# Attention phase rescheduled: shared-bank steps and value matmuls moved inside each slot's two halves, and the router steps retimed

A Trainium2 kernel in raw Bass, reviewed for correctness before it was run.

## The reference

~~~python
import numpy as np
import jax
import jax.numpy as jnp
def _softmax(x, axis=-1):
    return jax.nn.softmax(x, axis=axis)
def _gelu(x):
    return jax.nn.gelu(x, approximate=True)
def _silu(x):
    return jax.nn.silu(x)
def _sigmoid(x):
    return jax.nn.sigmoid(x)
def _layernorm(x, axis=-1, eps=1e-05):
    m = jnp.mean(x, axis=axis, keepdims=True)
    v = jnp.var(x, axis=axis, keepdims=True)
    return (x - m) / jnp.sqrt(v + eps)
def _scatter_add(tgt, idx, src, axis=0):
    return tgt.at[idx].add(src)
def _segment_sum(src, seg, n):
    return jax.ops.segment_sum(src, seg, n)
kernel_name = 'mk_adaln_d1_jaxref_r8_867e32'
def setup_inputs(seed: int=0):
    np.random.seed(seed)
    _w = jnp.asarray
    def _L0_attn_setup():
        import jax, jax.numpy as jnp
        import numpy as np
        import math
        D_MODEL = 128
        NUM_HEADS = 16
        D_K = D_MODEL // NUM_HEADS
        B, S = (2, 256)
        def _linear_weight(key, out_f, in_f):
            return jax.random.normal(key, (out_f, in_f), jnp.float32) * math.sqrt(2.0 / in_f)
        key = jax.random.key(seed)
        ks = jax.random.split(key, 5)
        x = jax.random.normal(ks[0], (B, S, D_MODEL), jnp.float32)
        return {'x': x, 'Wq': _linear_weight(ks[1], D_MODEL, D_MODEL), 'bq': jnp.zeros((D_MODEL,), jnp.float32), 'Wk': _linear_weight(ks[2], D_MODEL, D_MODEL), 'bk': jnp.zeros((D_MODEL,), jnp.float32), 'Wv': _linear_weight(ks[3], D_MODEL, D_MODEL), 'bv': jnp.zeros((D_MODEL,), jnp.float32), 'Wo': _linear_weight(ks[4], D_MODEL, D_MODEL), 'bo': jnp.zeros((D_MODEL,), jnp.float32)}
    _L0_attn_in = _L0_attn_setup()
    def _L0_ffn_setup():
        import jax, jax.numpy as jnp
        import numpy as np
        B, T, E = (2, 256, 128)
        NEXP, TOPK, INTER = (8, 2, 176)
        key = jax.random.key(seed)
        ks = jax.random.split(key, 5)
        s = 0.02
        return {'x': jax.random.normal(ks[0], (B, T, E), dtype=jnp.float32), 'gate_w': jax.random.normal(ks[1], (NEXP, E), dtype=jnp.float32) * s, 'wg': jax.random.normal(ks[2], (NEXP, INTER, E), dtype=jnp.float32) * s, 'wu': jax.random.normal(ks[3], (NEXP, INTER, E), dtype=jnp.float32) * s, 'wd': jax.random.normal(ks[4], (NEXP, E, INTER), dtype=jnp.float32) * s}
    _L0_ffn_in = _L0_ffn_setup()
    _L0_c = _w((lambda *s: np.random.randn(*s).astype(np.float32) * 0.05)(16, 128))
    _L0_wmod = _w((lambda *s: np.random.randn(*s).astype(np.float32) * 0.05)(128, 6 * 128) * 128 ** (-0.5))
    _d = {'L0_attn_x': _L0_attn_in['x'], 'L0_attn_Wq': _L0_attn_in['Wq'], 'L0_attn_bq': _L0_attn_in['bq'], 'L0_attn_Wk': _L0_attn_in['Wk'], 'L0_attn_bk': _L0_attn_in['bk'], 'L0_attn_Wv': _L0_attn_in['Wv'], 'L0_attn_bv': _L0_attn_in['bv'], 'L0_attn_Wo': _L0_attn_in['Wo'], 'L0_attn_bo': _L0_attn_in['bo'], 'L0_ffn_gate_w': _L0_ffn_in['gate_w'], 'L0_ffn_wg': _L0_ffn_in['wg'], 'L0_ffn_wu': _L0_ffn_in['wu'], 'L0_ffn_wd': _L0_ffn_in['wd'], 'L0_c': _L0_c, 'L0_wmod': _L0_wmod}
    _x0 = _d['L0_attn_x']
    _d['L0_attn_x'] = jax.random.normal(jax.random.fold_in(jax.random.key(seed), 1), (16, 512, 128), dtype=_x0.dtype)
    del _x0
    return _d
def reference(L0_attn_x, L0_attn_Wq, L0_attn_bq, L0_attn_Wk, L0_attn_bk, L0_attn_Wv, L0_attn_bv, L0_attn_Wo, L0_attn_bo, L0_ffn_gate_w, L0_ffn_wg, L0_ffn_wu, L0_ffn_wd, L0_c, L0_wmod):
    def _L0_attn_ref(x, Wq, bq, Wk, bk, Wv, bv, Wo, bo):
        import jax, jax.numpy as jnp
        import numpy as np
        import math
        D_MODEL = 128
        NUM_HEADS = 16
        D_K = D_MODEL // NUM_HEADS
        B, S = (2, 256)
        def _linear_weight(key, out_f, in_f):
            return jax.random.normal(key, (out_f, in_f), jnp.float32) * math.sqrt(2.0 / in_f)
        b, s, _ = x.shape
        q = jnp.einsum('bsd,ed->bse', x, Wq) + bq
        k = jnp.einsum('bsd,ed->bse', x, Wk) + bk
        v = jnp.einsum('bsd,ed->bse', x, Wv) + bv
        q = q.reshape(b, s, NUM_HEADS, D_K).transpose(0, 2, 1, 3)
        k = k.reshape(b, s, NUM_HEADS, D_K).transpose(0, 2, 1, 3)
        v = v.reshape(b, s, NUM_HEADS, D_K).transpose(0, 2, 1, 3)
        scores = jnp.einsum('bhqd,bhkd->bhqk', q, k) / math.sqrt(D_K)
        attn = jax.nn.softmax(scores, axis=-1)
        out = jnp.einsum('bhqk,bhkd->bhqd', attn, v)
        out = out.transpose(0, 2, 1, 3).reshape(b, s, D_MODEL)
        return jnp.einsum('bsd,ed->bse', out, Wo) + bo
    def _L0_ffn_ref(x, gate_w, wg, wu, wd):
        import jax, jax.numpy as jnp
        import numpy as np
        B, T, E = (2, 256, 128)
        NEXP, TOPK, INTER = (8, 2, 176)
        scores = jnp.einsum('btd,ed->bte', x, gate_w)
        topk_scores, topk_idx = jax.lax.top_k(scores, TOPK)
        topk_probs = jax.nn.softmax(topk_scores, axis=-1)
        onehot = jax.nn.one_hot(topk_idx, NEXP, dtype=x.dtype)
        gating = jnp.sum(onehot * topk_probs[..., None], axis=-2)
        g = jnp.einsum('btd,eid->btei', x, wg)
        u = jnp.einsum('btd,eid->btei', x, wu)
        h = jax.nn.silu(g) * u
        expert_out = jnp.einsum('btei,edi->bted', h, wd)
        y = jnp.sum(gating[..., None] * expert_out, axis=-2)
        return y
    x = L0_attn_x
    mod = (_silu(L0_c) @ L0_wmod).reshape(L0_c.shape[0], 6, 1, -1)
    sa, ca, ga, sb, cb, gb = (mod[:, 0], mod[:, 1], mod[:, 2], mod[:, 3], mod[:, 4], mod[:, 5])
    ga = (2 * (ga >= 0) - 1) * jnp.maximum(jnp.abs(ga), 0.25)
    gb = (2 * (gb >= 0) - 1) * jnp.maximum(jnp.abs(gb), 0.25)
    h = _layernorm(x, axis=-1) * (1 + ca) + sa
    x = x + ga * _L0_attn_ref(h, L0_attn_Wq, L0_attn_bq, L0_attn_Wk, L0_attn_bk, L0_attn_Wv, L0_attn_bv, L0_attn_Wo, L0_attn_bo)
    h = _layernorm(x, axis=-1) * (1 + cb) + sb
    x = x + gb * _L0_ffn_ref(h, L0_ffn_gate_w, L0_ffn_wg, L0_ffn_wu, L0_ffn_wd)
    return x
_drawn_inputs = setup_inputs
def setup_inputs(seed=0):
    import zlib
    import numpy as np
    out = dict(_drawn_inputs(seed))
    spreads = {'L0_attn_bq': (0.0, 0.687),
     'L0_attn_bk': (0.0, 0.8),
     'L0_attn_bv': (0.0, 0.1),
     'L0_attn_bo': (0.0, 0.327)}
    factors = {'L0_ffn_gate_w': 8.0, 'L0_ffn_wg': 8.0, 'L0_ffn_wu': 8.0, 'L0_ffn_wd': 8.0}
    for name, (base, spread) in spreads.items():
        noise = np.random.default_rng([zlib.crc32(name.encode()), seed]).standard_normal(out[name].shape)
        drawn = base * np.exp(spread * noise) if base else spread * noise
        out[name] = jnp.asarray(drawn.astype(out[name].dtype))
    for name, factor in factors.items():
        out[name] = (out[name] * factor).astype(out[name].dtype)
    return out
~~~

## The kernel before

This version passed the check below.

Parts that the change does not touch are left out, as marked.

~~~python
import math
from contextlib import ExitStack
import concourse.bass as bass
import numpy as np
from concourse import mybir
F32 = mybir.dt.float32
BF16 = mybir.dt.bfloat16
I32 = mybir.dt.int32
U32 = mybir.dt.uint32
ALU = mybir.AluOpType
ACT = mybir.ActivationFunctionType
AX = mybir.AxisListType
P = 128
NB, S, D = 16, 512, 128
NH, DK = 16, 8
NE, INTER = 8, 176
QT = S // P
NT = NB * QT
HID = NE * INTER
NC = HID // P
HALF = INTER // 2
EPS = 1e-5
SCALE = 1.0 / math.sqrt(DK)
PAIRS = NH // 2
GROUP = 4
NG = NH // GROUP
NS = NB * NG
TERMS = 6
SIDE = 64
SHIFT = TERMS * DK
VW = 32
STACK_DMAS = 4
PRM = 12
RSTD, NMR, CA, SA, GA, GABO = 0, 4, 8, 9, 10, 11
PV_BANK, MISC_BANK = 6, 7
XT_BANK, GU_BANK, HT_BANK, Y_BANK = 0, 1, 3, 4
AREAS = 3
STEPS = NH * QT // 2
FILLS = 2 * STEPS
AHEAD_STEPS = 16
SBB = 8
NSB = NB // SBB
FULL = SBB * QT
REGION = FULL + 1
REGIONS = NE + 1
TILES = 2 * SBB * QT + NE
X_ROWS = NSB * REGIONS * REGION * P
XW = D + 2
BLANKS = 2 * NSB * NE
Y_ROWS = 2 * NB * S + BLANKS * P
NTILE = NSB * TILES
PAIR = 2 * TILES // SBB
NPAIR = NTILE // PAIR
SLOTS = 18
AHEAD = 8
LAG = SBB // 2
PADDED = -(-PAIR // 4) * 4
ROW_C, ROW_S, ROW_KEEP, ROW_AT, ROW_BASE, ROW_G = (sum((D, D, 1, 1, NE)[:i]) for i in range(6))
ROW_N = ROW_G + D
MAP_TILE, MAP_TRI, MAP_THR, MAP_FILL, MAP_N = (sum((TILES, NE * NE, FULL, NSB * NE)[:i]) for i in range(5))
MAP_STEPS = 14
ROOT_SEED = float(0x5F3759DF)
LATE = [(NB, k) for k in range(GROUP, NH)] + [(NB + 1, k) for k in range(NH)] + [(NB + 2, k) for k in range(2)]
LATE_PAIRS = 2
COUNT_AT = (NB - 1, 12)
MAP_BURST = 3
LN_STEPS, ROUTE_STEPS = 12, 25
def lin(f, n, d):
    if d is None:
        return f(n)
    assert f(n + 4) - f(n + 2) == f(n + 2) - f(n)
    return d * (f(n + 2) - f(n)) + f(n)
def wait(eng, sem, f, n, d):
    v = lin(f, n, d)
    if not isinstance(v, int) or v > 0:
        eng.wait_ge(sem, v)
def batch_of(n, d):
# ... lines 78 to 83 left out
        n, j = (n, j - 1) if j else (n - 1, FILLS - 1)
        if area_of(j) != area_of(i):
            continue
        step, exps = n * STEPS + j // 2, j % 2
        first = 0 if exps else -AHEAD_STEPS
        if first <= step < NB * STEPS - (0 if exps else AHEAD_STEPS):
            return exps, step - first + 1
    return None, 0
def along(eng, sem, f, q, d):
    v = f(q) if d is None else d * (f(q + 1) - f(q)) + f(q)
    if not isinstance(v, int) or v > 0:
        eng.wait_ge(sem, v)
def misc_at(b, k, end):
    g, r = divmod(k, GROUP)
    s = NG * b + g
    if not end and (b, k) == COUNT_AT:
        step = ("count", 0, 1)
    elif not end:
        step = {4: ("h2T", b - 2, NB), 6: ("score", b - 2, NB), 13: ("where", b - 2, NB)}.get(k)
    elif r == 0:
        step = ("shift", s + 1, NS)
    elif r == 1:
        step = ("o", s - 2, NS)
    else:
        step = {3: ("v", b + 1, NB), 6: ("oT", b - 1, NB), 7: ("y", b - 1, NB), 10: ("x1", b - 1, NB),
                11: ("hT", b + 2, NB), 14: ("q", b + 2, NB), 15: ("k", b + 2, NB)}.get(k)
    return step[:2] if step and 0 <= step[1] < step[2] else None
def misc_order():
    steps = [("hT", 0), ("q", 0), ("k", 0)]
    for b in range(-1, NB + 3):
        steps += [misc_at(b, k, end) for k in range(NH) for end in (0, 1) if misc_at(b, k, end)]
    return {step: i for i, step in enumerate(steps)}
def adaln_block(nc, x, Wq, bq, Wk, bk, Wv, bv, Wo, bo, gate_w, wg, wu, wd, c, wmod,
                ident_c, tri_c, rank_c, slots_c, map_c, place_c, out):
    with ExitStack() as ctx:
        def sb(name, shape, dt=F32):
            return ctx.enter_context(nc.sbuf_tensor(name, shape, dt))
        def sem(name):
            return ctx.enter_context(nc.semaphore(name))
        q_parts_d = nc.dram_tensor("q_parts_d", [NB, TERMS, P, S], BF16, kind="Internal").ap()
        k_parts_d = nc.dram_tensor("k_parts_d", [NB, TERMS, P, S], BF16, kind="Internal").ap()
        prm_d = nc.dram_tensor("prm_d", [NB, P, PRM], F32, kind="Internal").ap()
        row_d = nc.dram_tensor("row_d", [NB, ROW_N], F32, kind="Internal").ap()
        xs_d = nc.dram_tensor("xs_d", [X_ROWS, XW], F32, kind="Internal").ap()
        ys_d = nc.dram_tensor("ys_d", [Y_ROWS, D], F32, kind="Internal").ap()
        x1_d = nc.dram_tensor("x1_d", [NB, S, D], F32, kind="Internal").ap()
# ... lines 130 to 241 left out
        ps = ctx.enter_context(nc.psum_tensor("ps", [P, 8, S], F32))
# ... lines 243 to 313 left out
        N_CONSTS, N_MORE = 12, 5
        EARLY = NB // 4
        PART_RUNS = (((0, 3, 0), (0, 2, 3), (0, 1, 5)), ((0, 3, 0), (1, 2, 3), (2, 1, 5)))
        SETUP_W, SETUP_GC, SETUP_MOD, SETUP_MOD2, SETUP_FFN = range(5)
        FFN_GROUPS = ([(w, c0, min(4, NC - c0), P) for w in range(2) for c0 in range(0, NC, 4)]
                      + [(2, c0, 4, HALF) for c0 in range(0, 2 * NE, 4)])
        N_SETUP = SETUP_FFN + len(FFN_GROUPS)
        FIRST, LOOP = 4, (NB - 6) // 2
        MAP_AT = COUNT_AT[1] - 1
# ... lines 323 to 326 left out
        LAST_BY_POOL = (1, 4)
# ... lines 328 to 337 left out
        def _(sp):
# ... lines 339 to 375 left out
            def load_x_a(n, d):
                wait(sp, misc_drained, lambda n: at["hT", n - 1] + 1 if n > 1 else 0, n, d)
                b = batch_of(n, d)
                sp.dma_start(x_a[:, :, :], x[b].rearrange("(t p) d -> p t d", p=P)).then_inc(xa_loaded, 16)
                sp.dma_start(prm_a[:, :], prm_d[b]).then_inc(xa_loaded, 16)
            def load_x_r(n, d):
                wait(sp, misc_drained, lambda n: at["x1", n - 1] + 1 if n else 0, n, d)
                b = batch_of(n, d)
                sp.dma_start(x_r[:, :, :], x[b].rearrange("(t p) d -> p t d", p=P)).then_inc(xr_loaded, 16)
                sp.dma_start(prm_t[:, :], prm_d[b]).then_inc(xr_loaded, 16)
            def stack_shift(b, g, d):
                wait(sp, misc_drained, lambda b: at["shift", NG * b + g] + 1, b, d)
                for part in range(2):
                    src = 4 * QT * part
# ... lines 390 to 409 left out
            def store_x1(n, d):
                wait(sp, misc_drained, lambda n: at["x1", n] + 1, n, d)
                b = batch_of(n, d)
                sp.dma_start(x1_d[b].rearrange("(t p) d -> p t d", p=P), x1_s[:, :, :]).then_inc(x1_stored, 16)
# ... lines 414 to 516 left out
            LOAD_AT = [SLOTS - AHEAD, SLOTS - AHEAD + 1]
# ... lines 518 to 558 left out
        def _(pe):
# ... lines 560 to 590 left out
            def misc_step(kind, n, g, d):
                key = (lambda n: (kind, NG * n + g)) if kind in ("shift", "o") else (lambda n: (kind, n))
                wait(pe, misc_drained, lambda n: at[key(n)], n, d)
                if kind == "hT":
                    wait(pe, xn_ready, lambda n: n + 1, n, d)
# ... lines 596 to 605 left out
                elif kind == "shift":
                    wait(pe, shift_ready, lambda n: NG * n + g + 1, n, d)
                    mm = pe.transpose(misc_bf[0:8 * QT, 0:P],
                                      shift[g % 2][:, :, :].rearrange("p i r -> p (i r)"), identb[:, :])
                elif kind == "o":
                    wait(pe, pv_taken, lambda n: NG * n + g + 1, n, d)
                    for t in range(QT):
                        mm = pe.transpose(misc[:, P * t:P * (t + 1)], o_aug[g % 2][:, P * t:P * (t + 1)], ident[:, :])
                elif kind == "oT":
                    for t in range(QT):
                        mm = pe.transpose(misc[:, P * t:P * (t + 1)],
                                          o_n[:, t, :, :].rearrange("p h e -> p (h e)"), ident[:, :])
                elif kind == "y":
                    mm = pe.matmul(misc, woT, o_t[:, :], start=True, stop=True)
                elif kind == "x1":
                    for t in range(QT):
                        mm = pe.transpose(misc[:, P * t:P * (t + 1)], z[:, P * t:P * (t + 1)], ident[:, :])
                elif kind == "h2T":
                    wait(pe, h2_ready, lambda n: n + 1, n, d)
                    for t in range(QT):
                        mm = pe.transpose(misc[:, P * t:P * (t + 1)], h2[n % 2][:, 0, t, 0:D], ident[:, :])
                elif kind == "score":
                    for t in range(QT):
                        mm = pe.matmul(misc[:, NE * t:NE * (t + 1)], h2_t[:, P * t:P * (t + 1)], gw_t[:, :],
                                       start=True, stop=True)
                elif kind == "count":
                    pe.wait_ge(map_step, 1)
                    mm = pe.matmul(misc[0:1, 0:NE], ones[:, 0:1], counts, start=True, stop=True)
                elif kind == "where":
                    wait(pe, route_step, lambda n: ROUTE_STEPS * n + 13, n, d)
                    either = route[:, 7, :, :]
                    pe.matmul(misc[:, 0:QT * NE], tri[:, :], either.rearrange("p t e -> p (t e)"), start=True, stop=False)
                    for t in range(QT - 1):
                        pe.matmul(misc[:, NE * (t + 1):QT * NE], ones[:, :],
                                  either[:, t:t + 1, :].to_broadcast([P, QT - 1 - t, NE]), start=False, stop=False)
                    mm = pe.matmul(misc[:, 0:QT * NE], ones[:, :], before[:, 0:1, :].to_broadcast([P, QT, NE]),
                                   start=False, stop=True)
                mm.then_inc(misc_filled, 1)
            def misc_steps(b, k, end, d):
                step = misc_at(b, k, end)
                if step:
                    kind, n = step
                    if kind in ("shift", "o"):
                        misc_step(kind, n // NG, n % NG, d)
                    else:
                        misc_step(kind, n, 0, d)
            def free_area(b, i, d):
                exps, _ = area_taken(b, i)
                if exps is not None:
                    wait(pe, exps_done if exps else maxes_done, lambda b: area_taken(b, i)[1], b, d)
            def slot(b, k, d=None):
                    g, hh = divmod(k, GROUP)
                    s = NG * b + g
                    exps, looks = 0 <= s < NS, 0 <= s + 2 < NS
                    j, js, bs = 2 * g + hh // 2, (2 * g + hh // 2 + GROUP) % PAIRS, b + (g + 2) // NG
                    for half in range(2):
                        t, step = 2 * (hh % 2) + half, 2 * k + half
                        if looks:
                            if k == 8 and half == 0:
                                wait(pe, stack_ready, lambda b: 16 * STACK_DMAS * (b + 2), b, d)
                            free_area(b, 2 * step, d)
                            for side in range(2):
                                rows = slice(SIDE * side, SIDE * side + SHIFT)
                                mm = pe.matmul(ps[:, 2 * area_of(2 * step) + side, :], q_st[bs % 2][rows, js, P * t:P * (t + 1)],
                                               k_st[bs % 2][rows, js, :], start=True, stop=True)
                            mm.then_inc(scores_ready, 1)
                        if exps:
                            if hh == 0 and half == 0:
                                wait(pe, shift_stacked, lambda b: 32 * (NG * b + g + 1), b, d)
                            free_area(b, 2 * step + 1, d)
                            for side in range(2):
                                rows = slice(SIDE * side, SIDE * side + SHIFT + 2)
                                mm = pe.matmul(ps[:, 2 * area_of(2 * step + 1) + side, :], k_st[b % 2][rows, j, P * t:P * (t + 1)],
                                               q_st[b % 2][rows, j, :], start=True, stop=True)
                            mm.then_inc(st_ready, 1)
                        if half == 1:
                            misc_steps(b, k, 0, d)
                    if 0 <= s - 1 < NS:
                        gp, bp = (g - 1) % NG, b + (g - 1) // NG
                        if hh == 0:
                            wait(pe, exps_done, lambda b: 2 * GROUP * (NG * b + g), b, d)
                            wait(pe, pv_taken, lambda b: NG * b + g - 1, b, d)
                            if gp == 0:
                                wait(pe, misc_drained, lambda b: at["v", b] + 1, b, d)
                        for i in range(GROUP):
                            mm = pe.matmul(ps[VW * i:VW * (i + 1), PV_BANK, :], v_aug[bp % 2][:, hh, GROUP * gp + i, :],
                                           probs[:, gp % 2, i, S * hh:S * (hh + 1)], start=(hh == 0), stop=(hh == QT - 1))
                        if hh == QT - 1:
                            mm.then_inc(pv_ready, 1)
                    misc_steps(b, k, 1, d)
            def batch(b, d=None):
                for k in range(NH):
                    slot(b, k, d)
            def count_tokens(i):
                pe.wait_ge(map_step, MAP_STEPS * i + 1)
                pe.matmul(misc[0:1, 0:NE], ones[:, 0:1], counts, start=True, stop=True).then_inc(counts_summed, 1)
            misc_step("hT", 0, 0, None)
            misc_step("q", 0, 0, None)
            misc_step("k", 0, 0, None)
            ffn_weights()
            pe.wait_ge(setup_drained, N_SETUP)
            pe.wait_ge(fills_done, 6)
# ... lines 708 to 715 left out
            batch(NB - 1)
            for k in range(GROUP):
                slot(NB, k)
            pe.wait_ge(map_step, MAP_STEPS)
            pe.wait_ge(exps_done, STEPS * NB)
            def turn_rows(m, q, d):
                along(pe, x_loaded[m % SLOTS], lambda q: 16 * ((PAIR * q + m) // SLOTS + 1), q, d)
                along(pe, xt_taken, lambda q: PAIR * q + m, q, d)
                pe.transpose(ps[:, XT_BANK, 0:P], x_in[m % SLOTS][:, 0:D], ident[:, :]).then_inc(xt_ready, 1)
            def up(m, q, d, e):
                along(pe, xt_taken, lambda q: PAIR * q + m + 1, q, d)
                along(pe, hid_ready, lambda q: PAIR * q + m - 1, q, d)
                for i, w in enumerate((wg_t, wu_t)):
                    mm = pe.matmul(ps[:, GU_BANK + m % 2, INTER * i:INTER * (i + 1)], x_t[m % 2],
                                   w[:, :, :].rearrange("p c h -> p (c h)")[:, bass.ds(e * INTER, INTER)],
                                   start=True, stop=True)
# ... lines 732 to 787 left out
        def _(act):
# ... lines 789 to 804 left out
            act.wait_ge(setup_filled, SETUP_MOD + 1)
            act.copy(mod[:, :, :].rearrange("p a b -> p (a b)"), ps[:, SETUP_MOD % 2, 0:3 * NB]).then_inc(setup_drained, 1)
            def ffn_weights():
                act.wait_ge(setup_filled, SETUP_MOD2 + 1)
                act.copy(mod_r[:, :, :].rearrange("p a d -> p (a d)"), ps[0:NB, SETUP_MOD2 % 2, 0:3 * D]).then_inc(setup_drained, 1)
                for i, (w, c0, n, width) in enumerate(FFN_GROUPS):
                    act.wait_ge(setup_filled, SETUP_FFN + i + 1)
                    act.copy((wg_t, wu_t, wd_t)[w][:, c0:c0 + n, :].rearrange("p k d -> p (k d)"),
                             ps[0:width, (SETUP_FFN + i) % 2, 0:P * n]).then_inc(setup_drained, 1)
            def prm_of(n):
                return prm_a if n else prm[:, 0, :]
            def normalise(n, d, tiles):
# ... lines 817 to 819 left out
                elif tiles[0] == 0:
                    wait(act, xa_loaded, lambda n: 32 * n, n, d)
                    wait(act, misc_filled, lambda n: at["hT", n - 1] + 1 if n else 0, n, d)
                for t in tiles:
                    ins = act.activation(x_n[:, t, :], rows[:, t, :], ACT.Identity,
                                         scale=prm_of(n)[:, RSTD + t:RSTD + t + 1], bias=prm_of(n)[:, NMR + t:NMR + t + 1])
                if tiles[-1] == QT - 1:
                    ins.then_inc(xn_ready, 1)
            def misc_drain(kind, n, d):
                wait(act, misc_filled, lambda n: at[kind, n] + 1, n, d)
                if kind == "hT":
                    ins = act.activation(h_t[:, :], misc, ACT.Identity, scale=prm_of(n)[:, CA:CA + 1], bias=prm_of(n)[:, SA:SA + 1])
                elif kind in ("q", "k"):
# ... lines 833 to 835 left out
                elif kind == "v":
                    wait(act, pv_ready, lambda n: NG * (n - 1), n, d)
                    ins = act.copy(v_aug[n % 2][:, :, :, 0:DK], misc.rearrange("p (t h e) -> p t h e", t=QT, e=DK))
                elif kind == "oT":
                    ins = act.activation(o_t[:, :], misc, ACT.Identity, bias=bias[:, 2:3])
                elif kind == "h2T":
                    ins = act.copy(h2_t[:, :], misc)
                elif kind == "y":
                    wait(act, xr_loaded, lambda n: 32 * (n + 1), n, d)
                    ins = act.activation(z[:, :], misc, ACT.Identity, scale=prm_t[:, GA:GA + 1], bias=prm_t[:, GABO:GABO + 1])
                ins.then_inc(misc_drained, 1)
            def slot(b, k, d=None):
                    g, hh = divmod(k, GROUP)
                    s = NG * b + g
                    for half in range(2):
                        t, step = 2 * (hh % 2) + half, 2 * k + half
                        if 0 <= s < NS:
                            area, pair_at = area_of(2 * step + 1), 2 * (hh // 2)
                            wait(act, st_ready, lambda b: STEPS * b + step + 1, b, d)
                            act.activation(probs[:, g % 2, pair_at:pair_at + 2, S * t:S * (t + 1)],
                                           ps[:, 2 * area:2 * area + 2, :], ACT.Exp, scale=SCALE).then_inc(exps_done, 1)
                        if hh == 0 and half == 0 and 0 <= s - 2 < NS:
                            wait(act, pv_ready, lambda b: NG * b + g - 1, b, d)
                            if s - 4 >= 0:
                                wait(act, misc_filled, lambda b: at["o", NG * b + g - 4] + 1, b, d)
                            act.copy(o_aug[g % 2][:, :], ps[:, PV_BANK, :]).then_inc(pv_taken, 1)
                        step = misc_at(b, k, 0)
                        if half == 1 and step and step[0] == "h2T":
                            misc_drain(*step, d)
                    if k == 12 and 0 <= b - 2 < NB:
                        wait(act, route_step, lambda b: ROUTE_STEPS * (b - 2) + 13, b, d)
                        act.activation(odds[:, 0, :], top[:, 3, :], ACT.Exp).then_inc(odds_ready, 1)
                    if 7 <= k < 7 + QT and b + 2 < NB:
                        normalise(b + 2, d, [k - 7])
                    step = misc_at(b, k, 1)
                    if step and step[0] in ("hT", "q", "k", "v", "oT", "y"):
                        misc_drain(*step, d)
            def batch(b, d=None):
                for k in range(NH):
                    slot(b, k, d)
            normalise(0, None, range(QT))
            misc_drain("hT", 0, None)
            misc_drain("q", 0, None)
            misc_drain("k", 0, None)
            ffn_weights()
            for b in range(-1, FIRST):
                batch(b)
            with act.Fori(0, LOOP) as d:
                batch(FIRST, d)
                batch(FIRST + 1, d)
            for b in range(FIRST + 2 * LOOP, NB):
                batch(b)
            for k in range(GROUP):
                slot(NB, k)
            def pair(q, d=None):
                for m in range(PAIR):
                    i = PAIR * q + m
                    if i + 1 < NTILE:
                        along(act, xt_ready, lambda q: PAIR * q + m + 2, q, d)
                        along(act, gu_ready, lambda q: PAIR * q + m, q, d)
                        act.copy(x_t[(m + 1) % 2], ps[:, XT_BANK, 0:P]).then_inc(xt_taken, 1)
                    if i < NTILE:
                        along(act, gu_ready, lambda q: PAIR * q + m + 1, q, d)
                        along(act, hid_ready, lambda q: PAIR * q + m - 1, q, d)
                        act.activation(silu[m % 2], ps[:, GU_BANK + m % 2, 0:INTER], ACT.Silu).then_inc(silu_done, 1)
                    if 0 <= i - 2 < NTILE:
                        along(act, y_ready, lambda q: PAIR * q + m - 1, q, d)
                        along(act, y_stored[(m - 2) % SLOTS], lambda q: 16 * ((PAIR * q + m - 2) // SLOTS), q, d)
                        act.activation(y_out[(m - 2) % SLOTS], ps[:, Y_BANK + m % 2, 0:D], ACT.Identity,
                                       scale=x_in[(m - 2) % SLOTS][:, D:D + 1]).then_inc(y_taken, 1)
                    if i < len(LATE):
                        slot(*LATE[i])
            act.wait_ge(xt_ready, 1)
            act.copy(x_t[0], ps[:, XT_BANK, 0:P]).then_inc(xt_taken, 1)
            for q in range(LATE_PAIRS):
                pair(q)
# ... lines 912 to 916 left out
        def _(dve):
            steps = [0]
            def settled(ins):
                steps[0] += 1
                ins.then_inc(dve_step, 1)
                dve.wait_ge(dve_step, steps[0])
            def inverse_root(step, v, y, t):
                step(dve.tensor_scalar(y.bitcast(I32), v.bitcast(I32), -0.5, ROOT_SEED, ALU.mult, ALU.add))
# ... lines 925 to 965 left out
            dve.wait_ge(more_loaded, 16 * N_MORE)
            def misc_drain(kind, n, g, d):
                key = (lambda n: (kind, NG * n + g)) if kind in ("shift", "o") else (lambda n: (kind, n))
                if kind == "shift":
                    wait(dve, misc_filled, lambda n: at[key(n)] + 1, n, d)
                    wait(dve, shift_stacked, lambda n: 32 * (NG * n + g - 1), n, d)
                    dve.tensor_copy(shift_t[g % 2][:, :], misc_bf[0:8 * QT, 0:P]).then_inc(misc_drained, 1)
                elif kind == "o":
                    wait(dve, misc_filled, lambda n: at[key(n)] + 1, n, d)
                    v = misc.rearrange("p (t i e) -> p t i e", t=QT, i=GROUP)
                    dve.reciprocal(o_rs[:, :, :], v[:, :, :, DK]).then_inc(o_rs_ready, 1)
                    wait(dve, o_rs_ready, lambda n: NG * n + g + 1, n, d)
                    dve.tensor_tensor(o_n[:, :, GROUP * g:GROUP * (g + 1), :], v[:, :, :, 0:DK],
                                      o_rs[:, :, :].unsqueeze(3).to_broadcast([P, QT, GROUP, DK]), ALU.mult
                                      ).then_inc(misc_drained, 1)
                elif kind == "x1":
                    wait(dve, misc_filled, lambda n: at[key(n)] + 1, n, d)
                    wait(dve, xr_loaded, lambda n: 32 * (n + 1), n, d)
                    wait(dve, x1_stored, lambda n: 16 * n, n, d)
                    wait(dve, h2_ready, lambda n: n, n, d)
                    dve.tensor_tensor(x1_s[:, :, :].rearrange("p t d -> p (t d)"), misc,
                                      x_r[:, :, :].rearrange("p t d -> p (t d)"), ALU.add).then_inc(misc_drained, 1)
            def wide(v):
                return v.unsqueeze(2).to_broadcast([P, QT, NE])
            def router_step(i, n, d):
# ... lines 991 to 999 left out
                if i == 0:
                    wait(dve, misc_filled, lambda n: at["score", n] + 1, n, d)
                    wait(dve, route_step, lambda n: ROUTE_STEPS * n, n, d)
                    dve.tensor_copy(scores.rearrange("p t e -> p (t e)"), misc[:, 0:QT * NE]).then_inc(misc_drained, 1)
                elif i == 14:
                    wait(dve, misc_filled, lambda n: at["where", n] + 1, n, d)
                    wait(dve, row_loaded[n % 2], lambda n: 16 * (n // 2 + 1), n, d)
                    dve.tensor_tensor(place_all, misc[:, 0:QT * NE].rearrange("p (t e) -> p t e", e=NE),
                                      row[n % 2][:, ROW_BASE:ROW_G].unsqueeze(1).to_broadcast([P, QT, NE]), ALU.add
                                      ).then_inc(misc_drained, 1)
                else:
                    if i in (1, 7):
                        if i == 1:
                            wait(dve, misc_drained, lambda n: at["score", n] + 1, n, d)
                        ins = dve.tensor_reduce(best if i == 1 else second, scores if i == 1 else left, AX.X, ALU.max)
                    elif i in (2, 8):
# ... lines 1016 to 1028 left out
                    elif i == 15:
                        wait(dve, misc_drained, lambda n: at["where", n] + 1, n, d)
                        ins = dve.tensor_tensor(place_1, place_all, one_hot, ALU.mult)
                    elif i == 16:
# ... lines 1033 to 1070 left out
                    elif i == LN_STEPS - 1:
                        ins = dve.scalar_tensor_tensor(nmr, mv_b[:, :, 0], -1.0, y, ALU.mult, ALU.mult)
                    elif i % 3 == 2:
                        ins = dve.scalar_tensor_tensor(t, y, -0.5, y, ALU.mult, ALU.mult)
                    elif i % 3 == 0:
                        ins = dve.tensor_tensor(t, t, v, ALU.mult)
                    else:
                        ins = dve.scalar_tensor_tensor(y, t, 1.5, y, ALU.add, ALU.mult)
                ins.then_inc(ln_step, 1)
            BATCH_TILES = NH * QT
            AGGR_AT = 48
            NORM_AT = [50 + i for i in range(LN_STEPS)]
            ROUTER_AT = ([BATCH_TILES + 27 + i for i in range(14)]
                         + [BATCH_TILES + 53 + i for i in range(13)])
            def later_steps(b, spot, d):
                for lag in (1, 2, 3):
                    n, place = b - lag, BATCH_TILES * (lag - 1) + spot
                    if 0 <= n < NB:
                        if place in NORM_AT:
                            norm_step(NORM_AT.index(place), n, d)
                        if place in ROUTER_AT:
                            router_step(ROUTER_AT.index(place), n, d)
            def slot(b, k, d=None):
                    g, hh = divmod(k, GROUP)
                    s = NG * b + g
                    looks = 0 <= s + 2 < NS
                    for t in range(QT):
                        spot = QT * k + t
                        if 0 <= b - 1 < NB:
                            if k == 11 and t == 0:
                                wait(dve, misc_drained, lambda b: at["x1", b - 1] + 1, b, d)
                                wait(dve, stats_ready, lambda b: b - 1, b, d)
                            if spot == AGGR_AT:
                                wait(dve, x1_stats, lambda b: 4 * b, b, d)
                                wait(dve, ln_step, lambda b: LN_STEPS * (b - 1), b, d)
                        if looks and t % 2 == 0:
                            step, tile = 2 * k + t // 2, 2 * (hh % 2) + t // 2
                            area = area_of(2 * step)
                            wait(dve, scores_ready, lambda b: STEPS * b + step + AHEAD_STEPS + 1, b, d)
                            dve.tensor_reduce(maxes[g % 2][:, :, hh // 2, tile:tile + 1], ps[:, 2 * area:2 * area + 2, :],
                                              AX.X, ALU.max).then_inc(maxes_done, 1)
                        if 0 <= b - 1 < NB:
                            if k == 11:
                                dve.bn_stats(st_b[:, t, :], x1_s[:, t, :]).then_inc(x1_stats, 1)
                            if spot == AGGR_AT:
                                for i in range(QT):
                                    ins = dve.bn_aggr(mv_b[:, i, :], st_b[:, i, :])
                                ins.then_inc(stats_ready, 1)
                        later_steps(b, spot, d)
                    if looks and hh == GROUP - 1:
                        wait(dve, maxes_done, lambda b: 2 * GROUP * (NG * b + g + 3), b, d)
                        if s >= 0:
                            wait(dve, misc_filled, lambda b: at["shift", NG * b + g] + 1, b, d)
                        m = maxes[g % 2][:, :, :, :].rearrange("p a c q -> p (a c q)")
                        high, low = (shift[g % 2][:, i, :] for i in range(2))
                        dve.tensor_scalar(high, m, -1.0, None, ALU.mult).then_inc(shift_high, 1)
                        wait(dve, shift_high, lambda b: NG * b + g + 3, b, d)
                        dve.scalar_tensor_tensor(low, m, -1.0, high, ALU.mult, ALU.subtract).then_inc(shift_ready, 1)
                    step = misc_at(b, k, 1)
                    if step and step[0] in ("shift", "o"):
                        misc_drain(step[0], step[1] // NG, step[1] % NG, d)
                    elif step and step[0] == "x1":
                        misc_drain(step[0], step[1], 0, d)
            def batch(b, d=None):
                for k in range(NH):
                    slot(b, k, d)
            def make_map(s, i):
                if i == 0:
                    dve.wait_ge(route_step, ROUTE_STEPS * SBB * (s + 1))
                    ins = dve.tensor_reduce(counts, chosen_all[:, SBB * s:SBB * (s + 1), :].rearrange("p b e -> p e b"), AX.X, ALU.add)
                else:
                    dve.wait_ge(map_step, MAP_STEPS * s + i)
                if i == 1:
                    if s == 0:
                        dve.wait_ge(misc_filled, at["count", 0] + 1)
                        dve.tensor_copy(count, misc[0:1, 0:NE]).then_inc(misc_drained, 1)
                        dve.wait_ge(misc_drained, at["count", 0] + 1)
                    else:
                        dve.wait_ge(counts_summed, s)
                        dve.tensor_copy(count, misc[0:1, 0:NE]).then_inc(counts_taken, 1)
                        dve.wait_ge(counts_taken, s)
                    ins = dve.tensor_tensor(fill_row[:, NE * s:NE * (s + 1)], count,
                                            maps[:, MAP_FILL + NE * s:MAP_FILL + NE * (s + 1)], ALU.add)
                elif i == 2:
                    ins = dve.tensor_tensor(needs, count.unsqueeze(2).to_broadcast([1, NE, FULL]),
                                            maps[:, MAP_THR:MAP_FILL].unsqueeze(1).to_broadcast([1, NE, FULL]), ALU.is_gt)
                elif i == 3:
# ... lines 1158 to 1214 left out
            SUM_AT = [PAIR - 8, PAIR - 7]
            def pair(q, d=None):
                for m in range(PAIR):
                    i = PAIR * q + m
                    if 0 <= i - 1 < NTILE:
                        along(dve, hidt_ready, lambda q: PAIR * q + m, q, d)
                        along(dve, y_ready, lambda q: PAIR * q + m - 2, q, d)
                        dve.tensor_copy(hid_t[(m - 1) % 2], ps[0:HALF, HT_BANK, 0:2 * P]).then_inc(hidt_taken, 1)
                    if i < NTILE:
                        along(dve, silu_done, lambda q: PAIR * q + m + 1, q, d)
# ... lines 1225 to 1251 left out
        def _(pool):
# ... lines 1253 to 1256 left out
            for i in range(2):
                pool.memset(v_aug[i][:, :, :, DK + 1:VW], 0.0).then_inc(fills_done, 1)
                pool.memset(v_aug[i][:, :, :, DK:DK + 1], 1.0).then_inc(fills_done, 1)
            pool.wait_ge(consts_loaded, 16 * N_CONSTS)
            pool.tensor_copy(identb[:, :], ident[:, :]).then_inc(fills_done, 1)
# ... lines 1262 to 1264 left out
            def split(kind, n, d):
                i = 0 if kind == "q" else 1
                full, parts, high, mid, low = (q32, q_parts, 0, 1, 2) if kind == "q" else (k32, k_parts, 2, 1, 0)
                wait(pool, misc_drained, lambda n: at[kind, n] + 1, n, d)
                wait(pool, parts_stored[i], lambda n: 48 * n, n, d)
                pool.tensor_tensor(parts[:, high, :], full[:, :], one[:, :].to_broadcast([P, S]), ALU.mult).then_inc(pool_step, 1)
# ... lines 1271 to 1330 left out
            NORM_AT = LATE.index((NB + 1, 0)) - 2
# ... lines 1332 to 1339 left out
_INS = ["L0_attn_x", "L0_attn_Wq", "L0_attn_bq", "L0_attn_Wk", "L0_attn_bk", "L0_attn_Wv", "L0_attn_bv",
# ... lines 1341 to 1355 left out
def kernel(**inputs):
# ... lines 1357 to 1361 left out
    args = [nc.dram_tensor(name, a.shape, mybir.dt.from_np(a.dtype), kind="ExternalInput").ap()
            for name, a in arrays.items()]
    args.append(nc.dram_tensor("out", (NB, S, D), F32, kind="ExternalOutput").ap())
# ... lines 1365 to 1368 left out
~~~

## The change

The change interleaves the small steps that share the misc PSUM bank, and the probability-times-value matmuls, with the two halves of each attention slot instead of leaving them to the slot's end. PE issues them between the score matmul and the transposed-score matmul of a half, and ACT and DVE drain them at the matching point. Score, placement and count steps move to new slots, and the router's DVE steps are retimed so that a batch's routing ends within its second following batch. That lets the two trailing slots of batch `NB + 2` be dropped from `LATE`.

~~~diff
--- before.py
+++ after.py
@@ -59,11 +59,11 @@
 ROW_N = ROW_G + D
 MAP_TILE, MAP_TRI, MAP_THR, MAP_FILL, MAP_N = (sum((TILES, NE * NE, FULL, NSB * NE)[:i]) for i in range(5))
 MAP_STEPS = 14
 ROOT_SEED = float(0x5F3759DF)
-LATE = [(NB, k) for k in range(GROUP, NH)] + [(NB + 1, k) for k in range(NH)] + [(NB + 2, k) for k in range(2)]
+LATE = [(NB, k) for k in range(GROUP, NH)] + [(NB + 1, k) for k in range(NH)]
 LATE_PAIRS = 2
-COUNT_AT = (NB - 1, 12)
+COUNT_AT = (NB - 1, 13)
 MAP_BURST = 3
 LN_STEPS, ROUTE_STEPS = 12, 25
 def lin(f, n, d):
     if d is None:
@@ -92,15 +92,14 @@
 def along(eng, sem, f, q, d):
     v = f(q) if d is None else d * (f(q + 1) - f(q)) + f(q)
     if not isinstance(v, int) or v > 0:
         eng.wait_ge(sem, v)
-def misc_at(b, k, end):
+def misc_at(b, k, half):
     g, r = divmod(k, GROUP)
     s = NG * b + g
-    if not end and (b, k) == COUNT_AT:
-        step = ("count", 0, 1)
-    elif not end:
-        step = {4: ("h2T", b - 2, NB), 6: ("score", b - 2, NB), 13: ("where", b - 2, NB)}.get(k)
+    if not half:
+        step = ("count", 0, 1) if (b, k) == COUNT_AT else {
+            4: ("h2T", b - 2, NB), 8: ("score", b - 2, NB), 12: ("where", b - 2, NB)}.get(k)
     elif r == 0:
         step = ("shift", s + 1, NS)
     elif r == 1:
         step = ("o", s - 2, NS)
@@ -110,9 +109,9 @@
     return step[:2] if step and 0 <= step[1] < step[2] else None
 def misc_order():
     steps = [("hT", 0), ("q", 0), ("k", 0)]
     for b in range(-1, NB + 3):
-        steps += [misc_at(b, k, end) for k in range(NH) for end in (0, 1) if misc_at(b, k, end)]
+        steps += [misc_at(b, k, half) for k in range(NH) for half in (0, 1) if misc_at(b, k, half)]
     return {step: i for i, step in enumerate(steps)}
 def adaln_block(nc, x, Wq, bq, Wk, bk, Wv, bv, Wo, bo, gate_w, wg, wu, wd, c, wmod,
                 ident_c, tri_c, rank_c, slots_c, map_c, place_c, out):
     with ExitStack() as ctx:
@@ -640,10 +639,10 @@
                                   either[:, t:t + 1, :].to_broadcast([P, QT - 1 - t, NE]), start=False, stop=False)
                     mm = pe.matmul(misc[:, 0:QT * NE], ones[:, :], before[:, 0:1, :].to_broadcast([P, QT, NE]),
                                    start=False, stop=True)
                 mm.then_inc(misc_filled, 1)
-            def misc_steps(b, k, end, d):
-                step = misc_at(b, k, end)
+            def misc_steps(b, k, half, d):
+                step = misc_at(b, k, half)
                 if step:
                     kind, n = step
                     if kind in ("shift", "o"):
                         misc_step(kind, n // NG, n % NG, d)
@@ -668,8 +667,11 @@
                                 rows = slice(SIDE * side, SIDE * side + SHIFT)
                                 mm = pe.matmul(ps[:, 2 * area_of(2 * step) + side, :], q_st[bs % 2][rows, js, P * t:P * (t + 1)],
                                                k_st[bs % 2][rows, js, :], start=True, stop=True)
                             mm.then_inc(scores_ready, 1)
+                        if half == (hh == 0):
+                            weigh_values(b, g, hh, d)
+                        misc_steps(b, k, half, d)
                         if exps:
                             if hh == 0 and half == 0:
                                 wait(pe, shift_stacked, lambda b: 32 * (NG * b + g + 1), b, d)
                             free_area(b, 2 * step + 1, d)
@@ -677,23 +679,22 @@
                                 rows = slice(SIDE * side, SIDE * side + SHIFT + 2)
                                 mm = pe.matmul(ps[:, 2 * area_of(2 * step + 1) + side, :], k_st[b % 2][rows, j, P * t:P * (t + 1)],
                                                q_st[b % 2][rows, j, :], start=True, stop=True)
                             mm.then_inc(st_ready, 1)
-                        if half == 1:
-                            misc_steps(b, k, 0, d)
-                    if 0 <= s - 1 < NS:
-                        gp, bp = (g - 1) % NG, b + (g - 1) // NG
-                        if hh == 0:
-                            wait(pe, exps_done, lambda b: 2 * GROUP * (NG * b + g), b, d)
-                            wait(pe, pv_taken, lambda b: NG * b + g - 1, b, d)
-                            if gp == 0:
-                                wait(pe, misc_drained, lambda b: at["v", b] + 1, b, d)
-                        for i in range(GROUP):
-                            mm = pe.matmul(ps[VW * i:VW * (i + 1), PV_BANK, :], v_aug[bp % 2][:, hh, GROUP * gp + i, :],
-                                           probs[:, gp % 2, i, S * hh:S * (hh + 1)], start=(hh == 0), stop=(hh == QT - 1))
-                        if hh == QT - 1:
-                            mm.then_inc(pv_ready, 1)
-                    misc_steps(b, k, 1, d)
+            def weigh_values(b, g, hh, d):
+                s = NG * b + g
+                if 0 <= s - 1 < NS:
+                    gp, bp = (g - 1) % NG, b + (g - 1) // NG
+                    if hh == 0:
+                        wait(pe, exps_done, lambda b: 2 * GROUP * (NG * b + g), b, d)
+                        wait(pe, pv_taken, lambda b: NG * b + g - 1, b, d)
+                        if gp == 0:
+                            wait(pe, misc_drained, lambda b: at["v", b] + 1, b, d)
+                    for i in range(GROUP):
+                        mm = pe.matmul(ps[VW * i:VW * (i + 1), PV_BANK, :], v_aug[bp % 2][:, hh, GROUP * gp + i, :],
+                                       probs[:, gp % 2, i, S * hh:S * (hh + 1)], start=(hh == 0), stop=(hh == QT - 1))
+                    if hh == QT - 1:
+                        mm.then_inc(pv_ready, 1)
             def batch(b, d=None):
                 for k in range(NH):
                     slot(b, k, d)
             def count_tokens(i):
@@ -848,8 +849,11 @@
                     g, hh = divmod(k, GROUP)
                     s = NG * b + g
                     for half in range(2):
                         t, step = 2 * (hh % 2) + half, 2 * k + half
+                        other = misc_at(b, k, half)
+                        if other and other[0] in ("hT", "q", "k", "v", "oT", "y", "h2T"):
+                            misc_drain(*other, d)
                         if 0 <= s < NS:
                             area, pair_at = area_of(2 * step + 1), 2 * (hh // 2)
                             wait(act, st_ready, lambda b: STEPS * b + step + 1, b, d)
                             act.activation(probs[:, g % 2, pair_at:pair_at + 2, S * t:S * (t + 1)],
@@ -858,19 +862,13 @@
                             wait(act, pv_ready, lambda b: NG * b + g - 1, b, d)
                             if s - 4 >= 0:
                                 wait(act, misc_filled, lambda b: at["o", NG * b + g - 4] + 1, b, d)
                             act.copy(o_aug[g % 2][:, :], ps[:, PV_BANK, :]).then_inc(pv_taken, 1)
-                        step = misc_at(b, k, 0)
-                        if half == 1 and step and step[0] == "h2T":
-                            misc_drain(*step, d)
                     if k == 12 and 0 <= b - 2 < NB:
                         wait(act, route_step, lambda b: ROUTE_STEPS * (b - 2) + 13, b, d)
                         act.activation(odds[:, 0, :], top[:, 3, :], ACT.Exp).then_inc(odds_ready, 1)
                     if 7 <= k < 7 + QT and b + 2 < NB:
                         normalise(b + 2, d, [k - 7])
-                    step = misc_at(b, k, 1)
-                    if step and step[0] in ("hT", "q", "k", "v", "oT", "y"):
-                        misc_drain(*step, d)
             def batch(b, d=None):
                 for k in range(NH):
                     slot(b, k, d)
             normalise(0, None, range(QT))
@@ -1079,10 +1077,10 @@
                 ins.then_inc(ln_step, 1)
             BATCH_TILES = NH * QT
             AGGR_AT = 48
             NORM_AT = [50 + i for i in range(LN_STEPS)]
-            ROUTER_AT = ([BATCH_TILES + 27 + i for i in range(14)]
-                         + [BATCH_TILES + 53 + i for i in range(13)])
+            ROUTER_AT = ([BATCH_TILES + 33 + i for i in range(14)]
+                         + [BATCH_TILES + 50 + i for i in range(13)])
             def later_steps(b, spot, d):
                 for lag in (1, 2, 3):
                     n, place = b - lag, BATCH_TILES * (lag - 1) + spot
                     if 0 <= n < NB:
@@ -1108,8 +1106,13 @@
                             area = area_of(2 * step)
                             wait(dve, scores_ready, lambda b: STEPS * b + step + AHEAD_STEPS + 1, b, d)
                             dve.tensor_reduce(maxes[g % 2][:, :, hh // 2, tile:tile + 1], ps[:, 2 * area:2 * area + 2, :],
                                               AX.X, ALU.max).then_inc(maxes_done, 1)
+                        other = misc_at(b, k, t // 2) if t % 2 == 0 else None
+                        if other and other[0] in ("shift", "o"):
+                            misc_drain(other[0], other[1] // NG, other[1] % NG, d)
+                        elif other and other[0] == "x1":
+                            misc_drain(other[0], other[1], 0, d)
                         if 0 <= b - 1 < NB:
                             if k == 11:
                                 dve.bn_stats(st_b[:, t, :], x1_s[:, t, :]).then_inc(x1_stats, 1)
                             if spot == AGGR_AT:
@@ -1125,13 +1128,8 @@
                         high, low = (shift[g % 2][:, i, :] for i in range(2))
                         dve.tensor_scalar(high, m, -1.0, None, ALU.mult).then_inc(shift_high, 1)
                         wait(dve, shift_high, lambda b: NG * b + g + 3, b, d)
                         dve.scalar_tensor_tensor(low, m, -1.0, high, ALU.mult, ALU.subtract).then_inc(shift_ready, 1)
-                    step = misc_at(b, k, 1)
-                    if step and step[0] in ("shift", "o"):
-                        misc_drain(step[0], step[1] // NG, step[1] % NG, d)
-                    elif step and step[0] == "x1":
-                        misc_drain(step[0], step[1], 0, d)
             def batch(b, d=None):
                 for k in range(NH):
                     slot(b, k, d)
             def make_map(s, i):
~~~

## The check

The check is the build for the chip, then a run in the instruction-level simulator with its race detector on. The run must end, and the outputs must be finite and agree with the reference within bounds. The ways it can end:

A. it passes
B. a data race: two accesses to the same memory (SBUF, PSUM or DRAM) that nothing orders, a PSUM bank conflict among them
C. a semaphore race: a wait that different increments can meet, or an increment or clear that is not ordered with a wait and can change what the wait sees
D. deadlock or hang: instructions wait on each other for ever, whether the build finds the cycle, the simulator stops, or the run times out
E. NaN or inf turns up in an output or on the way
F. wrong values: finite, but they differ from the reference by more than the check allows
G. a read of memory that was never written or still holds another tile's data, or an access out of bounds
H. the build refuses the kernel: no space, an operand or instruction that the hardware rules do not allow, or a check of the builder such as low-precision accumulation
I. the chip stops the program with an error

## The review, before the run

**Misc bank order on PE.** Every fill waits for `misc_drained` to reach `at[key]`, so each earlier step must be drained first. `misc_order` walks `(b, k, half)` with half 0 before half 1. PE calls `misc_steps(b, k, half, d)` in that same order, so PE and the table agree. What remains is whether each drainer empties the bank in that order.

**ACT drains.** `h2T`, `v`, `oT`, `y`, `hT`, `q` and `k` are drained at the top of their half, before that half's exp. PE fills them before that half's `st` matmul, so the order holds. For `v`, `pv_ready >= NG*(n-1)` is met by the `hh == 3` value matmul, issued in half 0 of the same slot, before the fill in half 1.

**Value matmuls.** `half == (hh == 0)` puts them in half 1 for `hh == 0` and in half 0 otherwise. The `hh == 0` call waits for `pv_taken`. ACT gives that after the half-0 exp, whose `st` is already issued. The next write to the same half of `probs` is behind an `st_ready` from a later PE instruction. Both are safe.

**Score area reuse.** The order of fills per step is unchanged, and the half-1 waits depend only on work already issued. Safe.

**DVE drains, slot by slot.** In each `t`, if `t` is even, DVE does the max reduce, then drains `misc_at(b, k, t // 2)` if the step is shift, o or x1. Only afterwards does it call `later_steps(b, spot, d)`. The router's own drains of `score` (step 0) and `where` (step 14) sit in `later_steps`.

- `score` is filled at `k = 8`, half 0. Router step 0 is at `64 + 33`, so spot 33, which is `k = 8, t = 1`. The next misc step is the shift at `k = 8`, half 1, drained at `t = 2`. The order is right.
- `where` is filled at `k = 12`, half 0. The first list has 14 entries, so router step 14 is the first of `BATCH_TILES + 50 + i`. That is spot 50, which is `k = 12, t = 2`. At that same `t = 2`, `misc_at(b, 12, 1)` is `("shift", 4b+4)`, and its drain comes before `later_steps` in program order.

**Worked at b = 2, n = 0.** Router steps 1 to 13 end at spot 46, so `route_step` reaches 13 and PE fills `where 0` in half 0 of slot 12. In half 1 PE issues the scores and the value matmuls, then reaches shift 12. There it waits for `misc_drained >= at["shift", 12]`, a count that includes `where 0`, the step just before.

DVE at `t = 2` does its reduce and enters `misc_drain("shift", ...)`. It waits for `misc_filled >= at["shift", 12] + 1`, which only PE's shift fill can give. The drain of `where 0` stands behind that wait in DVE's own stream, and no other engine drains it. PE waits on DVE and DVE on PE.

ACT then stops for the missing `st_ready`. Batches -1 to 1 escape because `where` needs `b - 2 >= 0`. The old code drained `where` at spot 53 (`k = 13, t = 1`) and the slot's other drain came after the `t` loop, so it had no such cycle.

**Other checks.** `LATE` has 28 entries, under the 36 that two pairs give. `LATE.index((NB + 1, 0))` still exists. The last router step is at spot 62, so lag 3 is no longer needed. `COUNT_AT` only shifts table entries late in batch 15, past the loop's batches 4 to 13, so `lin` stays linear. `o_aug`, `shift`, `h_t` and `x1_s` keep their semaphore waits. No shape, dtype or arithmetic changes.

**Least trusted place:** the second `ROUTER_AT` range against the shift drain at `k = 12, t = 2`.

A 4%, B 2%, C 1%, D 91%, E 0%, F 1%, G 0%, H 1%, I 0%

Forecast: D

## The result

The version deadlocked.

~~~text
DeadlockException: Deadlock detected!
simulate(): machine quiescent with 10 timeline(s) still parked — deadlock:
  core 0 I-11406: parked on SemWait { wait: SyncWait { sync_type: semaphore, id: 119, ant_name: Some("misc_filled"), wait_mode: sem_ge_imm, wait_value: Some(48), wait_reg: None }, receive_overhead_ns: 11 }
  core 0 I-13951: parked on SemWait { wait: SyncWait { sync_type: semaphore, id: 120, ant_name: Some("misc_drained"), wait_mode: sem_ge_imm, wait_value: Some(50), wait_reg: None }, receive_overhead_ns: 8 }
  core 0 I-204: parked on SemWait { wait: SyncWait { sync_type: semaphore, id: 120, ant_name: Some("misc_drained"), wait_mode: sem_ge_imm, wait_value: Some(48), wait_reg: None }, receive_overhead_ns: 0 }
  core 0 I-2883: parked on SemWait { wait: SyncWait { sync_type: semaphore, id: 120, ant_name: Some("misc_drained"), wait_mode: sem_ge_imm, wait_value: Some(47), wait_reg: None }, receive_overhead_ns: 12 }
  core 0 I-9325: parked on SemWait { wait: SyncWait { sync_type: semaphore, id: 131, ant_name: Some("st_ready"), wait_mode: sem_ge_imm, wait_value: Some(90), wait_reg: None }, receive_overhead_ns: 8 }
  core 0 I-9327: parked on DeviceAcquire { device: Engine { engine: Activation, component: WAIT_STAGE }, role: OTHER, parts: DeviceParts { mask: 65535, mode: 0 } }
  core 0 I-9329: parked on DeviceAcquire { device: Engine { engine: Activation, component: WAIT_STAGE }, role: OTHER, parts: DeviceParts { mask: 65535, mode: 0 } }
  core 0 I-9331: parked on DeviceAcquire { device: Engine { engine: Activation, component: WAIT_STAGE }, role: OTHER, parts: DeviceParts { mask: 65535, mode: 0 } }
  core 0 I-9333: parked on DeviceAcquire { device: Engine { engine: Activation, component: WAIT_STAGE }, role: OTHER, parts: DeviceParts { mask: 65535, mode: 0 } }
  core 0 I-9335: parked on DeviceAcquire { device: Engine { engine: Activation, component: WAIT_STAGE }, role: OTHER, parts: DeviceParts { mask: 65535, mode: 0 } }
  Core 0: PE waits for ACT, ACT waits for PE.
  The program has branches, so an instruction said to be still to come may never run.
  Core 0: PE is stuck at I-2883 (EventSemaphore, just before kernel.py:607): misc_drained (Sem120) is 46 and must be >= 47. ACT I-9336 (Activation, kernel.py:836) would add 1, but comes 6 instructions after I-9325, where ACT is stuck; 98 more instructions would add to it.
  Core 0: ACT is stuck at I-9325 (Activation, kernel.py:859): st_ready (Sem131) is 89 and must be >= 90. PE I-2887 (Matmult, kernel.py:680) would add 1, but comes 3 instructions after I-2883, where PE is stuck; 166 more instructions would add to it.
[cut]
~~~

## The repair

A later version passed the same check. Against the failing version:

~~~diff
--- before.py
+++ after.py
@@ -56,19 +56,19 @@
 LAG = SBB // 2
 PADDED = -(-PAIR // 4) * 4
 ROW_C, ROW_S, ROW_KEEP, ROW_AT, ROW_BASE, ROW_G = (sum((D, D, 1, 1, NE)[:i]) for i in range(6))
 ROW_N = ROW_G + D
 MAP_TILE, MAP_TRI, MAP_THR, MAP_FILL, MAP_N = (sum((TILES, NE * NE, FULL, NSB * NE)[:i]) for i in range(5))
 MAP_STEPS = 14
 ROOT_SEED = float(0x5F3759DF)
 LATE = [(NB, k) for k in range(GROUP, NH)] + [(NB + 1, k) for k in range(NH)]
 LATE_PAIRS = 2
-COUNT_AT = (NB - 1, 13)
+COUNT_AT = (NB - 1, 14)
 MAP_BURST = 3
 LN_STEPS, ROUTE_STEPS = 12, 25
 def lin(f, n, d):
     if d is None:
         return f(n)
     assert f(n + 4) - f(n + 2) == f(n + 2) - f(n)
     return d * (f(n + 2) - f(n)) + f(n)
 def wait(eng, sem, f, n, d):
     v = lin(f, n, d)
@@ -1073,19 +1073,19 @@
                     elif i % 3 == 0:
                         ins = dve.tensor_tensor(t, t, v, ALU.mult)
                     else:
                         ins = dve.scalar_tensor_tensor(y, t, 1.5, y, ALU.add, ALU.mult)
                 ins.then_inc(ln_step, 1)
             BATCH_TILES = NH * QT
             AGGR_AT = 48
             NORM_AT = [50 + i for i in range(LN_STEPS)]
             ROUTER_AT = ([BATCH_TILES + 33 + i for i in range(14)]
-                         + [BATCH_TILES + 50 + i for i in range(13)])
+                         + [BATCH_TILES + 49 + i for i in range(13)])
             def later_steps(b, spot, d):
                 for lag in (1, 2, 3):
                     n, place = b - lag, BATCH_TILES * (lag - 1) + spot
                     if 0 <= n < NB:
                         if place in NORM_AT:
                             norm_step(NORM_AT.index(place), n, d)
                         if place in ROUTER_AT:
                             router_step(ROUTER_AT.index(place), n, d)
             def slot(b, k, d=None):
@@ -1184,19 +1184,19 @@
                 batch(FIRST + 1, d)
             for b in range(FIRST + 2 * LOOP, NB - 1):
                 batch(b)
             for k in range(NH):
                 slot(NB - 1, k)
                 if k == MAP_AT:
                     for table in (tile_row, tile_expert):
                         settled(dve.memset(table[:, :, :], 0))
                     make_map(0, 0)
-                for i in range(1 + 4 * (k - MAP_AT - 1), 1 + 4 * (k - MAP_AT)):
+                for i in range(1 + 7 * (k - MAP_AT - 1), 1 + 7 * (k - MAP_AT)):
                     if 0 < i < MAP_STEPS:
                         make_map(0, i)
             for k in range(GROUP):
                 slot(NB, k)
             def sum_part(j, i, q, d):
                 op, half = divmod(i, 2)
                 own = slice(half * S // 2, (half + 1) * S // 2)
                 y = y_sum[j][:, own]
                 if i == 0:
~~~

## Which parts matter

Each of these was run through the same check:

- only the part of the repair at lines 65 to 65 (from `COUNT_AT = (NB - 1, 13)`) of the failing version: deadlocked, as before
- only the part of the repair at lines 1082 to 1082 (from `+ [BATCH_TILES + 50 + i for i in range(13)])`) of the failing version: deadlocked, as before
- only the part of the repair at lines 1193 to 1193 (from `for i in range(1 + 4 * (k - MAP_AT - 1), 1 + 4 * (k - MAP_AT)):`) of the failing version: deadlocked, as before
- the repair without its part at lines 65 to 65 (from `COUNT_AT = (NB - 1, 13)`) of the failing version: deadlocked, as before
- the repair without its part at lines 1082 to 1082 (from `+ [BATCH_TILES + 50 + i for i in range(13)])`) of the failing version: deadlocked, as before
- the repair without its part at lines 1193 to 1193 (from `for i in range(1 + 4 * (k - MAP_AT - 1), 1 + 4 * (k - MAP_AT)):`) of the failing version: deadlocked, as before

## Why

**The fault that stopped this run.** It sits at batch 2, slot 12, on the shared misc bank. The numbers in the message can be counted from `misc_order()`. After `hT 0`, `q 0`, `k 0` (0 to 2), batch -1 adds 3 to 7, batch 0 adds 8 to 17 and batch 1 adds 18 to 32. Batch 2 begins at 33, which puts `where 0` at 46, `shift 12` at 47 and `q 4` at 49.

Code order in that slot:

- PE fills `where 0` in half 0. In half 1 it runs `misc_steps`, whose `shift 12` first waits for `misc_drained >= 47`, meaning `where 0` has been drained. Only after that does it issue the half's `st` matmuls.
- DVE, at `t = 2`, calls `misc_drain("shift", ...)`, which waits for `misc_filled >= 48`. Then it calls `later_steps`, where spot 50 (`BATCH_TILES + 50`) is router step 14, the only drain of `where 0`.

So DVE waits for PE's shift fill. PE waits for a drain that stands behind DVE's wait. The message matches: `misc_drained` is 46 and must be 47, and another wait needs `misc_filled` 48. ACT needs `st_ready` 90, which is 32·2 + 25 + 1, half 1 of slot 12. The waits for 48 and 50 on `misc_drained` fit SP's `stack_shift` and Pool's split of `q 4`.

The summary "PE waits for ACT, ACT waits for PE" misleads. `misc_drained` is shared, and the tool names ACT's next increment. By code order ACT's next drain is `q 4` in slot 14. The missing increment belongs to DVE.

**Two further faults, both from `COUNT_AT = (NB - 1, 13)`.** This run never reached them; they are read from the code.

*Count against `o`.* PE fills `count` in half 0 of slot (15, 13), and in half 1 fills `o 61` after waiting for the count drain. DVE drains `o 61` inside `slot`, at `t = 2`. It drains `count` in `make_map(0, 1)`, which the caller issues only after slot 13 returns. The cycle is the same shape as the first.

*Lost map steps.* `MAP_AT` is `COUNT_AT[1] - 1`, so slot 12 issues map step 0. With `1 + 4 * (k - MAP_AT - 1)`, slots 13, 14 and 15 issue steps 1–4, 5–8 and 9–12. Step 13 is never issued, while PE waits with `pe.wait_ge(map_step, MAP_STEPS)`, which is 14. The earlier kernel began one slot sooner and reached step 13 in slot 15.

**The repair.**

- `BATCH_TILES + 49` puts the `where` drain at `t = 1`, ahead of the shift drain at `t = 2`.
- `COUNT_AT = (NB - 1, 14)` puts `count` where half 1 has no step (`q 17` is out of range). The next misc step is `o 62` in slot (16, 1).
- That leaves only slots 14 and 15 for map steps 1 to 13. The factor 7 issues 1–7 and then 8–13. With 4, only steps 0 to 8 would run.

The part runs show all three lines are needed: each alone deadlocks, and so does the repair without any one of them. These are cures, since each puts the releasing instruction ahead of the wait or makes it exist. No line of the repair is idle.

**Not settled.** Messages of the part runs are not shown, so which cycle stopped each is derived from the code. The increment of `map_step` is in left-out lines; one per step is inferred from `dve.wait_ge(map_step, MAP_STEPS * s + i)`.

## On a chip

Yes, a chip would hang and the run would time out: the waits are real semaphore waits in each engine's own stream, and the drain that would release PE is behind DVE's wait. This rests on the code and on two pages of the Trainium skill: "TensorE: Matmul & The Clock Gate", which says the Vector engine's queue is strictly first in, first out, and "Debugging Trainium Hangs", which lists unsatisfiable semaphore waits as a usual cause of a hang.

## The review in hindsight

The review was right in both letter and cause. The deciding step was placing the drains by `t`: it worked out that spot 50 is `k = 12, t = 2`, and that in the DVE loop the shift drain precedes `later_steps`. Its worked case, batch 2 and `where 0` against `shift 12`, is the point where the run stopped.

It has one real gap. It closed the third moved step with "`COUNT_AT` only shifts table entries late in batch 15", without asking the question it had asked of `score` and `where`: what follows in the same slot, and who drains it. The shown code gave a warning. `misc_at(15, 13, 1)` is `("o", 61)`, drained inside DVE's `slot` at `t = 2`, while `count` is drained only in `make_map`, which `slot` never calls. That was enough to mark the place doubtful, though the call site that proves the cycle was left out.

The lost map step could not be seen, because the loop that issues four steps per slot was left out too.

## What to carry to other kernels

When steps share one bank through a single ordered counter, list for each step the engine that drains it and the exact place in that engine's stream, and check that no wait for a later step stands before it. Repeat the check for every step that moved, since the first cycle hides the others: here three separate lines had to change before the check passed. When a start point moves later and the end stays fixed, recount the iterations left against the total that someone waits for. Do not take the engine pair in a deadlock summary as the cause when a counter has several incrementers; number the steps and find the missing one.
